# A change to a kernel

A Trainium2 kernel in Tile. Each change is traced through the code before it is run; then its result is given, and at the end why.

## The inputs

From the reference program:

~~~python
kernel_name = 'mk_metaformer_d1_conv_nchw384_9ec653'
~~~

The reference program's inputs, by name, type and shape:

~~~text
x: float32 [8, 384, 32, 32]
L0_conv_ln_w: float32 [384]
L0_conv_ln_b: float32 [384]
L0_conv_in_proj_w: float32 [1536, 384]
L0_conv_conv_w: float32 [768, 3]
L0_conv_conv_b: float32 [768]
L0_conv_x_proj_w: float32 [56, 768]
L0_conv_dt_proj_w: float32 [768, 24]
L0_conv_dt_proj_b: float32 [768]
L0_conv_A_log: float32 [768, 16]
L0_conv_D: float32 [768]
L0_conv_out_proj_w: float32 [384, 768]
L0_conv_mlp_w1: float32 [1536, 384]
L0_conv_mlp_b1: float32 [1536]
L0_conv_mlp_w2: float32 [384, 1536]
L0_conv_mlp_b2: float32 [384]
L0_ffn_W1: float32 [1536, 384]
L0_ffn_b1: float32 [1536]
L0_ffn_W2: float32 [384, 1536]
L0_ffn_b2: float32 [384]
~~~

## The kernel

This version passes the check below. Parts that the changes do not touch are left out, as marked.

~~~python
import heapq
from collections import Counter
from contextlib import ExitStack, contextmanager
import numpy as np
import concourse.bass as bass
import concourse.tile as tile
from concourse import bass_isa, mybir
from concourse._compat import with_exitstack
from concourse.masks import make_identity
F32 = mybir.dt.float32
AF = mybir.ActivationFunctionType
ALU = mybir.AluOpType
AX = mybir.AxisListType
PSUM = bass.MemoryType.PSUM
DRAM = bass.MemoryType.DRAM
P = 128
B, C, L = 8, 384, 1024
KC = C // P
DI = 768
KD = DI // P
NS = 16
R = 24
HID = 1536
KH = HID // P
HK = KH // 2
T = 512
HALVES = [slice(0, T), slice(T, L)]
SQ = 4
DQ = P // SQ
NQUAD = NS // SQ
NJ = DI // DQ
DP = 2 * DQ
NP = DI // DP
G = P // DQ
TG = T // G
POOL_TILES = True
DTC = 3
NUM_GROUPS = 5
GS_B = B // NUM_GROUPS
NQ = NUM_GROUPS * GS_B
assert GS_B == 1
EPS_Q = 1e-05
QB = 128.0
Q_LO, Q_HI = -QB + EPS_Q, QB - EPS_Q
E1, E2 = 1e-06, 1e-05
E_FFN = 1e-05
MM = 0.86
SUMS = 1.2
SIGNAL = 0.1
IDLE = 0.7
PATIENCE = 0.0
SLACK = 1.0
LOAD_TABLE = 1.29
def c_act(n):
    return 0.22 + n * 0.00084
def c_dve(n):
    return 0.14 + n * 0.00105
def c_pool(n):
    return 0.13 + n * 0.0022
class Clock:
    WINDOW, LOW, HIGH = 3.413, 0.4, 0.82
    def __init__(self):
        self.window, self.busy, self.slow = 0, 0.0, True
    def run(self, now, cost):
        while cost > 0:
            while self.window < int(now / self.WINDOW):
                share = self.busy / self.WINDOW
                self.slow = share < self.HIGH if self.slow else share < self.LOW
                self.window, self.busy = self.window + 1, 0.0
            step = min(cost, MM / 2)
            took = step * (1 + self.slow)
            self.busy += min(took, (self.window + 1) * self.WINDOW - now)
            now, cost = now + took, cost - step
        return now
class Ring:
    def __init__(self, make, bufs):
        self.make = make
        self.free = [0.0] * bufs
        self.made, self.taken = Counter(), Counter()
class Piece:
    def __init__(self, ring, lane, shape, name):
        self.ring, self.lane, self.shape, self.name = ring, lane, shape, name
        self.index, self.real = ring.made[lane], None
        ring.made[lane] += 1
        self.left, self.last = 0, 0.0
        self.parts = {}
    def __getitem__(self, part):
        return self, part
class Fixed:
    ring = None
    def __init__(self, real):
        self.real, self.parts = real, {}
    def __getitem__(self, part):
        return self, part
# ... lines 95 to 99 left out
class Plan:
    ENGINES = ("PE", "ACT", "DVE", "POOL", "SP")
    def __init__(self):
        self.ops = []
        self.prio = (0,)
    @contextmanager
    def lane(self, n):
        prio, self.prio = self.prio, (n, *self.prio[1:])
        yield
        self.prio = prio
    def add(self, engine, cost, emit, r=(), w=(), claim=(), table=None, lock=False, size=0):
        op = Op()
        op.engine, op.cost, op.emit, op.table, op.lock = engine, cost, emit, table, lock
        op.size, op.prio = size, (*self.prio, len(self.ops))
        op.next, op.ready, op.tiles = [], 0.0, []
        op.slack = SLACK if self.prio[0] < 0 else 0.0
        deps = set()
        def parts_of(t):
            t, part = t if isinstance(t, tuple) else (t, None)
            if t not in op.tiles:
                op.tiles.append(t)
                if t.ring is not None:
                    t.left += 1
            if part is None:
                if None not in t.parts:
                    t.parts[None] = [None, []]
                return list(t.parts.values())
            if part not in t.parts:
                whole = t.parts.get(None)
                t.parts[part] = [whole[0], list(whole[1])] if whole else [None, []]
            return [t.parts[part]]
        for t in claim:
            t.left += 1
            op.tiles.append(t)
        for t in r:
            for p in parts_of(t):
                if p[0] is not None:
                    deps.add(p[0])
                p[1].append(op)
        for t in w:
            for p in parts_of(t):
                if p[0] is not None:
                    deps.add(p[0])
                deps.update(p[1])
                p[0], p[1] = op, []
        deps.discard(op)
        op.wants = len(deps)
        for d in deps:
            d.next.append(op)
        self.ops.append(op)
        return op
    def run(self):
        cands = {e: [op for op in self.ops if op.engine == e and not op.wants]
                 for e in self.ENGINES}
        free = dict.fromkeys(self.ENGINES, 0.0)
        table, dma_free, clock = None, 0.0, Clock()
        left, scanned = len(self.ops), 0
        def taken_by(op):
            return [t for t in op.tiles if t.ring is not None and t.real is None]
        def start_of(op):
            s, more = op.ready, Counter()
            for t in taken_by(op):
                ring, n = t.ring, more[t.ring]
                if len(ring.free) <= n or t.index != ring.taken[t.lane] + n:
                    return None
                more[ring] += 1
                s = max(s, heapq.nsmallest(n + 1, ring.free)[n] + SIGNAL)
            return s
        def choose(e, now, able):
            able = [op for s, op in able if s <= now]
            if e == "ACT":
                same = [op for op in able if op.table == table and table != "exp"]
                plain = [op for op in able if op.table in (None, "exp")]
                able = same if table is not None and same else plain or able
            if e in ("DVE", "POOL"):
                able = [op for op in able if op.prio[0] > 0 and op.ready <= now - PATIENCE] or [
                    op for op in able if op.prio[0] == 0] or able
            return min(able, key=rank)
        def rank(op):
            lane, b = op.prio[:2]
            if lane <= 0:
                first = (lane, b)
            elif lane in (1, 4, 11, 14):
                first = (1, b) if b <= scanned + 1 else (3, b)
            else:
                first = (2, b)
            return (*first, op.prio[2])
        while left:
            best = None
            for e in self.ENGINES:
                able = [(s, op) for op in cands[e] if (s := start_of(op)) is not None]
                if able:
                    s = max(free[e], min(able, key=lambda a: a[0])[0])
                    if best is None or s < best[0]:
                        best = s, e, able
            now, e, able = best
            op = choose(e, now, able)
            cands[e].remove(op)
            if op.prio[0] == 0:
                scanned = max(scanned, op.prio[1])
            left -= 1
            if e == "PE":
                while now - free[e] > IDLE and self.spare.ring.free[0:] and (
                    self.spare.ring.free[0] + SIGNAL <= free[e]
                ):
# ... lines 205 to 207 left out
                    self.fill()
                    free[e] = clock.run(free[e], MM / 2)
                    heapq.heappush(ring.free, free[e])
            for t in taken_by(op):
                heapq.heappop(t.ring.free)
                t.ring.taken[t.lane] += 1
                t.real = t.ring.make(t.shape, t.name)
            op.emit()
            cost = op.cost
            if op.table is not None and op.table != table:
                cost += LOAD_TABLE
                table = op.table
            if op.lock:
                now = max(now, free["POOL"])
            end = free[e] = clock.run(now, cost) if e == "PE" else now + cost
            if op.lock:
                free["POOL"] = max(free["POOL"], end)
            if e == "SP":
                dma_free = max(dma_free, end + 1.0) + op.size / 370e3
                end = dma_free + 0.9
            for t in op.tiles:
                if t.ring is not None:
                    t.left -= 1
                    t.last = max(t.last, end)
                    if not t.left:
                        heapq.heappush(t.ring.free, t.last)
            for n in op.next:
                n.wants -= 1
                n.ready = max(n.ready, end + n.slack + (0.0 if n.engine == e != "SP" else SIGNAL))
                if not n.wants:
                    cands[n.engine].append(n)
class Layer:
    def __init__(self, ctx, tc, a, out):
        self.tc, self.nc, self.a, self.out = tc, tc.nc, a, out
        self.plan = Plan()
        def pool(name, **kw):
            return ctx.enter_context(tc.tile_pool(name=name, bufs=1, **kw))
        self.const = pool("const")
        sbuf, psum, dram = pool("sbuf"), pool("psum", space=PSUM), pool("dram", space=DRAM)
        def ring(tag, bufs, where=sbuf):
            def make(shape, name):
                return where.tile(shape, F32, tag=tag, name=name, bufs=bufs)
            return Ring(make, bufs)
        self.rings = {
            "front": ring("front", 2), "t_f": ring("t_f", 2), "w_f": ring("w_f", 4),
            "dbc": ring("dbc", 1), "halo": ring("halo", 2),
            "dt_r": ring("dt_r", 3), "dtx_r": ring("dtx_r", 3), "u": ring("u", 6),
            "xr": ring("xr", 1), "zr": ring("zr", 1), "state": ring("state", 1),
            **{f"bc{i}": ring(f"bc{i}", 1) for i in range(2 * NQUAD)},
            "da": ring("da", 2, psum), "y": ring("y", 1, psum),
            "yg": ring("yg", 1), "hid": ring("hid", 2), "t_b": ring("t_b", 1), "w_b": ring("w_b", 4),
            "w6": ring("w6", 2), "res": ring("res", 3),
            "t_n": ring("t_n", 2), "w6_n": ring("w6_n", 2), "small": ring("small", 12),
            "mm": ring("mm", 3, psum), "sq": ring("sq", 2),
            "rstd": ring("rstd", 2),
        }
        def handed(name, shape):
            return Fixed(dram.tile(shape, F32, name=name))
        self.dram = {}
        for b in range(B):
            for name in ("dt", "dtx"):
                self.dram[name, b] = handed(f"{name}_d{b}", [DI, L])
            for name in ("xc", "z", "yg"):
                self.dram[name, b] = handed(f"{name}_d{b}", [NP, P, T])
            self.dram["rows", b] = handed(f"rows_d{b}", [2 * NS, L])
            if b < NQ:
                self.dram["mid", b] = handed(f"mid_d{b}", [C, L])
                self.dram["y1", b] = handed(f"y1_d{b}", [P, KH, L])
        self.bin = {
            "W1": handed("bin_w1", [KH, P, KC, P]), "W2": handed("bin_w2", [KC, P, KH, P]),
        }
        self.constants()
        self.plan.spare = self.piece("mm", [P, T], "spare")
        self.plan.fill = lambda: self.nc.tensor.matmul(
            self.plan.spare.real[:, : 2 * P], self.ones, self.spread[:, :2, :], start=True,
            stop=True,
        )
    def piece(self, ring, shape, name):
        return Piece(self.rings[ring], self.plan.prio[0], shape, name)
    def constants(self):
        nc, a, const = self.nc, self.a, self.const
        self.ones = const.tile([P, P], F32, name="ones")
        nc.vector.memset(self.ones, 1.0)
        ident = const.tile([P, P], F32, name="ident")
        make_identity(nc, ident)
        self.fold = const.tile([P, DQ], F32, name="fold")
        nc.vector.tensor_reduce(
            self.fold, ident.rearrange("p (d n) -> p d n", n=SQ), AX.X, ALU.add
        )
        self.spread = const.tile([P, G, P], F32, name="spread")
        for g in range(G):
            nc.vector.tensor_copy(
                self.spread[:, g, :], ident[:, g * DQ : g * DQ + 1].to_broadcast([P, P])
            )
        self.edge = const.tile([P, KD, 2], F32, name="edge")
        self.eps_m = const.tile([P, 1], F32, name="eps_m")
        nc.vector.memset(self.eps_m, E1 * E2)
        self.eps_f = const.tile([P, 1], F32, name="eps_f")
        nc.vector.memset(self.eps_f, E_FFN)
        def vec(name, k):
            v = const.tile([P, k], F32, name=f"v_{name}")
            nc.scalar.dma_start(v, a[name])
            return v
# ... lines 311 to 315 left out
        self.conv_w = const.tile([P, KD, 3], F32, name="conv_w")
        nc.scalar.dma_start(self.conv_w, a["conv_w"])
        self.a_neg = const.tile([P, NJ * NQUAD], F32, name="a_neg")
# ... lines 319 to 321 left out
        self.x_w = const.tile([P, KD, P], F32, name="x_w")
        nc.scalar.dma_start(self.x_w, a["x_proj_w"])
        self.dt_w = const.tile([P, DI], F32, name="dt_w")
        nc.scalar.dma_start(self.dt_w, a["dt_proj_w"])
    def load(self, to, view, src, r=(), size=0, cost=0.4):
        self.plan.add(
            "SP", cost, lambda: self.nc.sync.dma_start(view(to.real), src), r=r, w=[to],
            size=size,
        )
    def store(self, dst, frm, view, w, size, cost=0.4):
        t = frm[0] if isinstance(frm, tuple) else frm
        self.plan.add(
            "SP", cost, lambda: self.nc.sync.dma_start(dst, view(t.real)), r=[frm], w=w,
            size=size,
        )
    def weights(self, ring, k, src, r=()):
        w = self.piece(ring, [P, k, P], ring)
        self.load(w, lambda t: t, src, r=r, size=4 * P * k * P, cost=0.34)
        return w
    def matmuls(self, p, w, t, k0, n, start, stop, r, claim):
        def emit():
            for k in range(n):
                self.nc.tensor.matmul(
                    p.real, w.real[:, k, :], t.real[:, k0 + k, :],
                    start=start and k == 0, stop=stop and k == n - 1,
                )
        self.plan.add("PE", n * MM, emit, r=[w, *r], w=[p], claim=claim)
    def mm3(self, w, t, r, claim, name):
        p = self.piece("mm", [P, T], name)
        self.matmuls(p, w, t, 0, KC, True, True, r, claim)
        return p
    def act(self, out, in_, func, cost, r, w, table=None, **kw):
        self.plan.add(
            "ACT", cost,
            lambda: self.nc.scalar.activation(out(), in_(), func, **{
                k: v() if callable(v) else v for k, v in kw.items()
            }),
            r=r, w=w, table=table,
        )
    def norm(self, t, eps, scale):
        nc, add = self.nc, self.plan.add
        p_sum = self.piece("mm", [P, T], "p_sum")
        def total():
            for k in range(KC):
                nc.tensor.matmul(
                    p_sum.real, self.ones, t.real[:, k, :], start=(k == 0), stop=(k == KC - 1)
                )
        add("PE", KC * MM, total, r=[t], w=[p_sum])
        add("DVE", c_dve(KC * T), lambda: nc.vector.scalar_tensor_tensor(
            t.real, p_sum.real.unsqueeze(1).to_broadcast([P, KC, T]), -1.0 / C, t.real,
            ALU.mult, ALU.add,
        ), r=[p_sum], w=[t])
# ... lines 374 to 380 left out
            def var(k=k, sq=sq):
                for g in range(G):
                    nc.tensor.matmul(
                        p_var.real[g * DQ : (g + 1) * DQ, :], self.ones[:, :DQ],
                        sq.real[:, g * TG : (g + 1) * TG],
                        start=(k == 0), stop=(k == KC - 1),
                    )
# ... lines 388 to 395 left out
        def spread():
            for g in range(G):
                nc.tensor.matmul(
                    p_r.real[:, g * TG : (g + 1) * TG], self.spread[:, g, :], rstd.real,
                    start=True, stop=True,
                )
        add("PE", MM, spread, r=[rstd], w=[p_r])
        add("DVE", c_dve(KC * T), lambda: nc.vector.tensor_mul(
            t.real, t.real, p_r.real.unsqueeze(1).to_broadcast([P, KC, T])
        ), r=[p_r], w=[t])
    def s1(self, b):
        nc, a, add = self.nc, self.a, self.plan.add
        halo = self.piece("halo", [P, KD, 2], "halo")
        r_t, r_w, r_z, r_x = ("t_n", "w_b", "yg", "hid") if b == 1 else (
            "t_f", "w_f", "front", "front")
        def by_pair(name, half, t):
            d = self.dram[name, b]
            for i in range(2):
                to = d.real[i::2, half * DP : (half + 1) * DP, :].rearrange("k p l -> p k l")
                self.store(
                    to, t, lambda x, i=i: x[i * DP : (i + 1) * DP, :, :], [d[half, i]],
                    4 * DP * KD * T, 0.6,
                )
        def tiled(name, half, t):
            d = self.dram[name, b]
            to = d.real[:, HALVES[half]].rearrange("(k p) l -> p k l", p=P)
            self.store(to, t, lambda x: x, [d[half]], 4 * P * KD * T)
# ... lines 423 to 435 left out
        def gate(half):
# ... lines 437 to 444 left out
            all_z = [z[m] for m in range(KD)]
            self.act(lambda z=z: z.real, lambda z=z: z.real, AF.Silu, c_act(KD * T),
                     r=[], w=all_z, table="silu")
            by_pair("z", half, z[0])
        ts = [normed(half) for half in range(2)]
        for half, cols in enumerate(HALVES):
            t = ts[half]
            xc = self.piece(r_x, [P, KD, T], "xc")
            for m in range(KD):
                w = self.weights(r_w, KC, a["in_proj_w"][m])
                pm = self.mm3(w, t, [t[k] for k in range(KC)], [xc], "p_in")
                tap = [self.conv_w[:, m, j : j + 1] for j in range(3)]
                self.act(
                    lambda m=m, xc=xc: xc.real[:, m, :], lambda pm=pm: pm.real, AF.Identity,
                    c_act(T), r=[pm], w=[xc[m]], bias=self.conv_b[:, m : m + 1], scale=tap[2],
                )
                if half == 0:
                    add("ACT", 0.24, lambda m=m, pm=pm: nc.scalar.copy(
                        halo.real[:, m, :], pm.real[:, T - 2 :]
                    ), r=[pm], w=[halo[m]])
                for s in (1, 2):
                    add("DVE", c_dve(T) + 0.06, lambda m=m, xc=xc, pm=pm, s=s, tap=tap: (
                        nc.vector.scalar_tensor_tensor(
                            xc.real[:, m, s:], pm.real[:, : T - s], tap[2 - s],
                            xc.real[:, m, s:], ALU.mult, ALU.add,
                        )
                    ), r=[pm], w=[xc[m]])
            if half:
                def edge(xc=xc):
                    tmp = self.edge
                    for s in (1, 2):
                        tp = tmp[:, :, :s]
                        w = self.conv_w[:, :, 2 - s : 3 - s].to_broadcast([P, KD, s])
                        nc.vector.tensor_mul(tp, halo.real[:, :, 2 - s :], w)
                        nc.vector.tensor_add(xc.real[:, :, :s], xc.real[:, :, :s], tp)
                add("DVE", 0.7, edge, r=[halo[m] for m in range(KD)],
                    w=[xc[m] for m in range(KD)], lock=True)
            all_m = [xc[m] for m in range(KD)]
            self.act(lambda xc=xc: xc.real, lambda xc=xc: xc.real, AF.Silu, c_act(KD * T),
                     r=[], w=all_m, table="silu")
            by_pair("xc", half, xc[0])
            if half:
                gate(0)
            p_dbc = self.piece("mm", [P, T], "p_dbc")
            def x_proj(xc=xc, p_dbc=p_dbc):
                for k in range(KD):
                    nc.tensor.matmul(
                        p_dbc.real, self.x_w[:, k, :], xc.real[:, k, :],
                        start=(k == 0), stop=(k == KD - 1),
                    )
            dbc = self.piece("dbc", [P, T], "dbc")
            add("PE", KD * MM, x_proj, r=all_m, w=[p_dbc], claim=[dbc])
            add("ACT", 0.59, lambda dbc=dbc, p_dbc=p_dbc: nc.scalar.copy(dbc.real, p_dbc.real),
                r=[p_dbc], w=[dbc])
            d = self.dram["rows", b]
            self.store(d.real[:, cols], dbc, lambda x: x[DTC * DQ :, :], [d[half]],
                       4 * 2 * NS * T)
            dt = self.piece(r_x, [P, KD, T], "dt")
            for k in range(KD):
                i = k % DTC * DQ
                pd = self.piece("mm", [P, T], "p_dt")
                add("PE", MM / 2, lambda i=i, k=k, pd=pd, dbc=dbc: nc.tensor.matmul(
                    pd.real, self.dt_w[i : i + R, k * P : (k + 1) * P], dbc.real[i : i + R, :],
                    start=True, stop=True,
                ), r=[dbc], w=[pd], claim=[dt])
                self.act(
                    lambda k=k, dt=dt: dt.real[:, k, :], lambda pd=pd: pd.real, AF.Identity,
                    c_act(T), r=[pd], w=[dt[k]], bias=self.dt_b[:, k : k + 1],
                )
            self.act(lambda dt=dt: dt.real, lambda dt=dt: dt.real, AF.Softplus, c_act(KD * T),
                     r=[], w=[dt[k] for k in range(KD)], table="softplus")
            for k in range(KD):
                add("POOL", c_pool(T), lambda k=k, xc=xc, dt=dt: nc.gpsimd.tensor_mul(
                    xc.real[:, k, :], xc.real[:, k, :], dt.real[:, k, :]
                ), r=[dt[k]], w=[xc[k]])
            all_dt = [dt[k] for k in range(KD)]
            self.store_all("dt", b, half, dt, all_dt)
            self.store_all("dtx", b, half, xc, all_m)
            if half:
                gate(1)
    def store_all(self, name, b, half, t, parts):
        d = self.dram[name, b]
        to = d.real[:, HALVES[half]].rearrange("(k p) l -> p k l", p=P)
        self.plan.add("SP", 0.4, lambda: self.nc.sync.dma_start(to, t.real), r=parts,
                      w=[d[half]], size=4 * P * KD * T)
    def s2(self, b):
        if b in (0, B - 1):
            state = self.piece("state", [P, NJ * NQUAD], "state")
            for half in range(2):
                self.scan(b, half, state)
        else:
            self.scan(b, None, None)
    def scan(self, b, half, state):
        nc, add = self.nc, self.plan.add
        rows = self.dram["rows", b]
        both = range(2)
        halves = both if half is None else (half,)
        cols = slice(0, L) if half is None else HALVES[half]
        n = cols.stop - cols.start
        wide = L // n
        def load(r, view, src, d, keys, cost):
            self.plan.add("SP", cost, lambda: nc.sync.dma_start(view(r.real), src),
                          r=[d[k] for k in keys], w=[r], size=4 * P * n)
        def quad_rows(i):
            r = self.piece(f"bc{i}", [P, n], f"bc{i}")
            src = rows.real[i * SQ : (i + 1) * SQ, cols].unsqueeze(0).to_broadcast([DQ, SQ, n])
            load(r, lambda t: t, src, rows, halves, 0.53)
            return r
        def rep(name, js):
            r = self.piece(f"{name}_r", [P, wide, n], f"{name}_r")
            d = self.dram[name, b]
            for i, j in enumerate(js):
                src = d.real[j * DQ : (j + 1) * DQ, cols].unsqueeze(1)
                load(r, lambda t, i=i: t[:, i, :], src.to_broadcast([DQ, SQ, n]), d, halves, 0.53)
            return r
        groups = 2 * wide
        per_unit = DQ * groups
        b_q, c_q = {}, {}
        for m in range(DI // per_unit):
            py = self.piece("y", [P, T], "py")
            tiles = [range((2 * m + i) * wide, (2 * m + i + 1) * wide) for i in both]
            dts = [rep("dt", js) for js in tiles]
            dtxs = [rep("dtx", js) for js in tiles]
            for q in range(NQUAD):
                if q not in b_q:
                    b_q[q], c_q[q] = quad_rows(q), quad_rows(NQUAD + q)
                hcs = []
                for i, js in enumerate(tiles):
                    self.scan_tile(
                        hcs, [j * NQUAD + q for j in js], n, dts[i], dtxs[i], b_q[q], c_q[q],
                        state, half, self.on_pool(i, q),
                    )
                def sums(py=py, q=q, hcs=hcs):
                    parts = [
                        (h * DP + i * DQ, hc.real[:, 0, HALVES[h]]) for i, hc in enumerate(hcs)
                        for h in both
                    ] if half is None else [
                        ((2 * i + k) * DQ, hc.real[:, k, :]) for i, hc in enumerate(hcs)
                        for k in both
                    ]
                    for p0, hc in parts:
                        nc.tensor.matmul(
                            py.real[p0 : p0 + DQ, :], self.fold, hc,
                            start=(q == 0), stop=(q == NQUAD - 1),
                        )
                with self.plan.lane(-1):
                    add("PE", SUMS, sums, r=hcs, w=[py])
            def rows_of(name, half=half, m=m):
                if half is None:
                    return [(slice(0, P), m, slice(0, P))]
                mine = slice(half * DP, (half + 1) * DP)
                return [(slice(i * DP, (i + 1) * DP), 2 * m + i, mine) for i in both]
            def unit(name):
                r = self.piece(f"{name[0]}r", [P, T], f"{name[0]}r")
                d = self.dram[name, b]
                keys = [(h, i) for h in halves for i in both]
                for at, pair, its in rows_of(name):
                    self.plan.add("SP", 0.35, lambda at=at, pair=pair, its=its: (
                        nc.sync.dma_start(r.real[at, :], d.real[pair, its, :])
                    ), r=[d[k] for k in keys], w=[r], size=4 * P * n // wide)
                return r
            xr, zr = unit("xc"), unit("z")
            skip = self.d_pair if half is None else self.d_unit
            add("DVE", c_dve(T), lambda m=m, xr=xr, py=py, skip=skip: (
                nc.vector.scalar_tensor_tensor(
                    xr.real, xr.real, skip[:, m : m + 1], py.real, ALU.mult, ALU.add
                )
            ), r=[py], w=[xr])
            add("POOL", c_pool(T), lambda xr=xr, zr=zr: nc.gpsimd.tensor_mul(
                xr.real, xr.real, zr.real
            ), r=[zr], w=[xr])
# ... lines 616 to 620 left out
    def on_pool(self, i, q):
        return POOL_TILES and i == 1 and q % 2 == 1
    def scan_tile(self, hcs, cols, n, dt_r, dtx_r, bq, cq, state, half, on_pool):
        nc, add = self.nc, self.plan.add
        wide = len(cols)
        da, u = self.piece("da", [P, wide, n], "da"), self.piece("u", [P, wide, n], "u")
        hcs.append(u)
        def spread(t):
            t = t.real.unsqueeze(1)
            return t if wide == 1 else t.to_broadcast([P, wide, n])
        for k, col in enumerate(cols):
            self.act(
                lambda k=k: da.real[:, k, :], lambda k=k: dt_r.real[:, k, :], AF.Exp,
                0.26 + n * 0.00084, r=[dt_r], w=[da], table="exp",
                scale=self.a_neg[:, col : col + 1],
            )
        add("POOL", 2.36, lambda: nc.gpsimd.tensor_mul(u.real, dtx_r.real, spread(bq)),
            r=[dtx_r, bq], w=[u])
        to = u if on_pool else da
        for k, col in enumerate(cols):
            add("DVE", 0.13 + n * 0.0021, lambda k=k, col=col: nc.vector.tensor_tensor_scan(
                to.real[:, k, :], da.real[:, k, :], u.real[:, k, :],
                state.real[:, col : col + 1] if half else 0.0, ALU.mult, ALU.add,
            ), r=[da, u] + ([state[cols[0]]] if half else []), w=[to])
# ... lines 645 to 650 left out
            add("POOL", 2.36, lambda: nc.gpsimd.tensor_mul(u.real, u.real, spread(cq)),
                r=[cq], w=[u])
        else:
            add("DVE", 1.21, lambda: nc.vector.tensor_mul(u.real, da.real, spread(cq)),
                r=[da, cq], w=[u])
    def s3(self, b):
        nc, a, add = self.nc, self.a, self.plan.add
        yg_d = self.dram["yg", b]
        for half, cols in enumerate(HALVES):
# ... lines 660 to 674 left out
            for h in range(KH):
# ... lines 676 to 678 left out
                self.act(
                    lambda k=k, g=g: g.real[:, k, :], lambda pm=pm: pm.real,
                    AF.Identity, c_act(T), r=[pm], w=[g[k]], bias=self.mlp_b1[:, h : h + 1],
                )
                if k == HK - 1:
                    self.act(
                        lambda g=g: g.real, lambda g=g: g.real, AF.Gelu, c_act(HK * T),
                        r=[], w=[g[k] for k in range(HK)], table="gelu",
                    )
            for m in range(KC):
                rows = slice(m * P, (m + 1) * P)
                res = self.piece("res", [P, T], "res")
                self.load(res, lambda t: t, a["x"][b, rows, cols], r=[gs[1][0]], size=4 * P * T)
                po = self.mlp_out(lambda i, m=m: a["mlp_w2"][m, i], "w6", gs, [res], "p_o")
                add("DVE", c_dve(T), lambda m=m, res=res, po=po: (
                    nc.vector.scalar_tensor_tensor(
                        res.real, po.real, self.mlp_b2[:, m : m + 1], res.real, ALU.add, ALU.add
                    )
                ), r=[po], w=[res])
                if b < NQ:
                    mid = self.dram["mid", b]
                    self.store(mid.real[rows, cols], res, lambda t: t, [mid[half, m]], 4 * P * T)
                else:
                    self.store(self.out[b, rows, cols], res, lambda t: t, [], 4 * P * T)
    def mlp_out(self, src, ring, gs, claim, name, r=()):
        po = self.piece("mm", [P, T], name)
        for i, g in enumerate(gs):
            w = self.weights(ring, HK, src(i), r=r)
            need = [g[k] for k in range(HK)]
            self.matmuls(po, w, g, 0, HK, i == 0, i == 1, need, claim)
        return po
    def binarise(self, name, kt, n_out):
        nc, add = self.nc, self.plan.add
        gs = n_out // NUM_GROUPS
        used = NUM_GROUPS * gs
        w_d = self.bin[name]
        src = self.a[name].rearrange("(k p) m -> p k m", p=P)
        by_columns = n_out > T
        pieces = [
            (slice(0, kt), slice(i, i + T)) if by_columns else
            (slice(i // T, i // T + KC * T // n_out), slice(0, n_out))
            for i in (range(0, n_out, T) if by_columns else range(0, kt * T, KC * T * T // n_out))
        ]
        def loaded(ks, ms):
            w = self.piece("t_n", [P, ks.stop - ks.start, ms.stop - ms.start], "w")
            self.load(w, lambda t: t, src[:, ks, ms], size=4 * P * KC * T)
            return w
        sums = self.piece("yg", [P, n_out], "sums")
        for ks, ms in pieces:
            w = loaded(ks, ms)
            if ks.start == 0:
                pm = self.piece("mm", [P, ms.stop - ms.start], "p_sums")
            def total(ks=ks, w=w, pm=pm):
                for k in range(ks.start, ks.stop):
                    nc.tensor.matmul(
                        pm.real, self.ones, w.real[:, k - ks.start, :],
                        start=(k == 0), stop=(k == kt - 1),
                    )
            add("PE", (ks.stop - ks.start) * MM, total, r=[w], w=[pm])
            if ks.stop == kt:
                add("ACT", 0.59, lambda ms=ms, pm=pm: nc.scalar.copy(sums.real[:, ms], pm.real),
                    r=[pm], w=[sums])
        mean = self.piece("small", [P, NUM_GROUPS], "mean")
        def means():
            nc.vector.tensor_reduce(
                mean.real, sums.real[:, :used].rearrange("p (g m) -> p g m", g=NUM_GROUPS),
                AX.X, ALU.add,
            )
            nc.vector.tensor_scalar_mul(mean.real, mean.real, 1.0 / (gs * kt * P))
        add("DVE", c_dve(used) + 0.16, means, r=[sums], w=[mean])
        for ks, ms in pieces:
            w = loaded(ks, ms)
            m0, n = ms.start, min(ms.stop, used) - ms.start
            def centre(w=w, m0=m0, n=n):
                for g in range(NUM_GROUPS):
                    lo, hi = max(g * gs - m0, 0), min((g + 1) * gs - m0, n)
                    if lo < hi:
                        wg = w.real[:, :, lo:hi]
                        nc.gpsimd.tensor_scalar_sub(wg, wg, mean.real[:, g : g + 1])
            add("POOL", 2.5, centre, r=[mean], w=[w])
            sgn = self.piece("t_b", [P, ks.stop - ks.start, ms.stop - ms.start], "sgn")
            self.act(lambda sgn=sgn, n=n: sgn.real[:, :, :n], lambda w=w, n=n: w.real[:, :, :n],
                     AF.Sign, c_act(KC * T), r=[w], w=[sgn])
            def ste(w=w, sgn=sgn, m0=m0, n=n):
                wu, su = w.real[:, :, :n], sgn.real[:, :, :n]
                nc.gpsimd.tensor_sub(su, su, wu)
                nc.gpsimd.tensor_add(wu, wu, su)
                if m0 + n == used < n_out:
                    nc.gpsimd.memset(w.real[:, :, n:], 0.0)
            add("POOL", 2 * c_pool(KC * T), ste, r=[sgn], w=[w])
            for m in range(ms.start // P, ms.stop // P):
                self.store(
                    w_d.real[m, :, ks, :], w,
                    lambda t, m=m, m0=m0: t[:, :, m * P - m0 : (m + 1) * P - m0],
                    [w_d[ks.start, m]], 4 * P * (ks.stop - ks.start) * P,
                )
    def quant_scale(self, mx, n):
        nc, add = self.nc, self.plan.add
        m1, m2 = self.piece("small", [P, 1], "m1"), self.piece("small", [P, 1], "m2")
        q = self.piece("small", [P, 3], "q")
        add("DVE", 0.17, lambda: nc.vector.tensor_reduce(m1.real, mx.real, AX.X, ALU.max),
            r=[mx[k] for k in range(n)], w=[m1])
        add("POOL", 0.5, lambda: nc.gpsimd.partition_all_reduce(
            m2.real, m1.real, P, bass_isa.ReduceOp.absmax
        ), r=[m1], w=[m2])
        def scale():
            nc.vector.tensor_scalar_add(m2.real, m2.real, EPS_Q)
            nc.vector.tensor_scalar_mul(q.real[:, 1:2], m2.real, Q_LO / QB)
            nc.vector.tensor_scalar_mul(q.real[:, 2:3], m2.real, Q_HI / QB)
            nc.vector.reciprocal(q.real[:, 0:1], m2.real)
            nc.vector.tensor_scalar_mul(q.real[:, 0:1], q.real[:, 0:1], QB)
        add("DVE", 0.75, scale, w=[m2, q])
        return q
    def clip(self, view, n, parts, q):
        self.plan.add("POOL", 0.13 + n * 0.0009, lambda: self.nc.gpsimd.tensor_scalar(
            view(), view(), q.real[:, 2:3], q.real[:, 1:2], ALU.min, ALU.max
        ), r=[q], w=parts)
    def ffn(self, b):
        nc, add = self.nc, self.plan.add
        y1_d, mid = self.dram["y1", b], self.dram["mid", b]
        mx = self.piece("small", [P, KH * 2], "mx1")
        tn = []
        for half, cols in enumerate(HALVES):
            t = self.piece("t_n", [P, KC, T], "tn")
            src = mid.real[:, cols].rearrange("(k p) l -> p k l", p=P)
            with self.plan.lane(6):
                self.load(t, lambda x: x, src, r=[mid[half, m] for m in range(KC)],
                          size=4 * P * KC * T)
                self.norm(t, self.eps_f, 1.0 / C)
            tn.append(t)
        w_d = self.bin["W1"]
        need = list(w_d.parts)
        for m in range(KH):
            w = self.weights("w_b", KC, w_d.real[m], r=[w_d[p] for p in need if p[1] == m])
            for h, cols in enumerate(HALVES):
# ... lines 814 to 820 left out
                add("DVE", c_dve(T), lambda y=y, k=k: nc.vector.tensor_reduce(
                    mx.real[:, k : k + 1], y.real, AX.X, ALU.max, apply_absolute_value=True
                ), r=[y], w=[mx[k]])
                self.store(y1_d.real[:, m, cols], y, lambda t: t, [y1_d[h, m]], 4 * P * T)
        q1 = self.quant_scale(mx, KH * 2)
        mx2 = self.piece("small", [P, KC * 2], "mx2")
        w_d = self.bin["W2"]
        need = list(w_d.parts)
        y2 = []
        for h, cols in enumerate(HALVES):
            gs = [self.piece("hid", [P, HK, T], "gf") for _ in range(2)]
            for i, g in enumerate(gs):
                parts = [g[k] for k in range(HK)]
                add("SP", 0.45, lambda g=g, i=i, cols=cols: nc.sync.dma_start(
                    g.real, y1_d.real[:, i * HK : (i + 1) * HK, cols]
                ), r=[y1_d[k, m] for k in range(2) for m in range(KH)], w=parts,
                    claim=gs[i:], size=4 * P * HK * T)
                self.clip(lambda g=g: g.real, HK * T, parts, q1)
                self.act(
                    lambda g=g: g.real, lambda g=g: g.real, AF.Gelu, c_act(HK * T),
                    r=[q1], w=parts, table="gelu", scale=lambda: q1.real[:, 0:1],
                )
            yh = self.piece("t_n", [P, KC, T], "y2")
            y2.append(yh)
            for m in range(KC):
                pm = self.mlp_out(
                    lambda i, m=m: w_d.real[m][:, i * HK : (i + 1) * HK, :], "w6_n", gs, [yh], "p_y2",
                    r=[w_d[p] for p in need if p[1] == m],
                )
                self.act(
                    lambda m=m, yh=yh: yh.real[:, m, :], lambda pm=pm: pm.real, AF.Identity,
                    c_act(T), r=[pm], w=[yh[m]], bias=self.b2[:, m : m + 1],
                )
                k = 2 * m + h
                add("DVE", c_dve(T), lambda m=m, yh=yh, k=k: nc.vector.tensor_reduce(
                    mx2.real[:, k : k + 1], yh.real[:, m, :], AX.X, ALU.max,
                    apply_absolute_value=True,
                ), r=[yh[m]], w=[mx2[k]])
        q2 = self.quant_scale(mx2, KC * 2)
        for h, cols in enumerate(HALVES):
            yh = y2[h]
            parts = [yh[m] for m in range(KC)]
            self.clip(lambda yh=yh: yh.real, KC * T, parts, q2)
            for m in range(KC):
                rows = slice(m * P, (m + 1) * P)
                x1 = self.piece("res", [P, T], "x1")
                self.load(x1, lambda x: x, mid.real[rows, cols], r=[mid[h, m], q2],
                          size=4 * P * T)
                add("DVE", c_dve(T), lambda m=m, yh=yh, x1=x1: nc.vector.scalar_tensor_tensor(
                    x1.real, yh.real[:, m, :], q2.real[:, 0:1], x1.real, ALU.mult, ALU.add
                ), r=[q2, yh[m]], w=[x1], lock=True)
                self.store(self.out[b][rows, cols], x1, lambda x: x, [], 4 * P * T)
    def write_down(self):
        plan = self.plan
        for b in range(B):
            plan.prio = (11 if b == 1 else 1, b)
            self.s1(b)
            plan.prio = (0, b)
            self.s2(b)
            if b == 0:
                plan.prio = (5, b)
                self.binarise("W1", KC, HID)
                self.binarise("W2", KH, C)
            plan.prio = (2, b)
            self.s3(b)
            if b < NQ:
                plan.prio = (5, b)
                self.ffn(b)
@with_exitstack
def metaformer(ctx: ExitStack, tc: tile.TileContext, a, out):
    layer = Layer(ctx, tc, a, out)
    layer.write_down()
    with tc.manual_schedule():
        layer.plan.run()
def _laid_out(i):
    def cols(v):
        v = np.asarray(v)
        return v.reshape(-1, P, *v.shape[1:]).swapaxes(0, 1)
    def blocks(w):
        w = np.asarray(w)
        o, k = w.shape
        return w.reshape(o // P, P, k // P, P).transpose(0, 3, 2, 1)
# ... lines 903 to 912 left out
    for k in range(DTC):
        rows[k * DQ : k * DQ + R] = xw[:R]
        a["dt_proj_w"][k * DQ : k * DQ + R] = dw.T
    rows[DTC * DQ :] = xw[R:]
    a["x_proj_w"] = rows.reshape(P, KD, P).transpose(2, 1, 0)
    a["D_pair"] = np.tile(np.asarray(i[c + "D"]).reshape(NP, DP).T, (2, 1))
    w2 = blocks(i[c + "mlp_w2"])
    a["mlp_w2"] = w2.reshape(KC, P, 2, HK, P).swapaxes(1, 2)
    al = np.asarray(i[c + "A_log"]).reshape(NJ, DQ, NQUAD, SQ)
    a["A_log"] = al.transpose(1, 3, 0, 2).reshape(P, NJ * NQUAD)
    for n in ("W1", "W2"):
        a[n] = np.asarray(i[f + n]).T
# ... lines 925 to 927 left out
def kernel(**inputs):
# ... lines 929 to 934 left out
    for name, v in _laid_out(inputs).items():
        arrays[f"in_{name}"] = v
        args[name] = nc.dram_tensor(
            f"in_{name}", v.shape, mybir.dt.from_np(v.dtype), kind="ExternalInput"
        ).ap()
    out = nc.dram_tensor("out", (B, C, L), F32, kind="ExternalOutput").ap()
# ... lines 941 to 945 left out
~~~

## The check

Each version is built for the chip and then run in the instruction-level simulator with its race detector on. The run must end, and the outputs must be finite and agree with the reference within bounds. A version can fail by a data race, a semaphore race, a deadlock, NaN or inf, wrong values, a read of memory that it has not written, or a refusal by the build. The simulator fills memory that was never written with NaN and refuses most reads of bytes that still belong to an earlier tile. Tile gives a tile its slot at its first write; tiles of one tag take their slots in the order in which the code first writes them, while other ready work may be reordered; a deadlock over slots is found when the kernel is built.

## Change 1, to the kernel above

~~~diff
--- before.py
+++ after.py
@@ -45,9 +45,11 @@
 E1, E2 = 1e-06, 1e-05
 E_FFN = 1e-05
 MM = 0.86
-SUMS = 1.2
+SWITCH = 0.34
+BATCH = 1
 SIGNAL = 0.1
 IDLE = 0.7
+EARLY = 2
 PATIENCE = 0.0
 SLACK = 1.0
 LOAD_TABLE = 1.29
@@ -179,6 +181,8 @@
             lane, b = op.prio[:2]
             if lane <= 0:
                 first = (lane, b)
+            elif lane == 7:
+                first = (EARLY, b)
             elif lane in (1, 4, 11, 14):
                 first = (1, b) if b <= scanned + 1 else (3, b)
             else:
@@ -256,8 +260,8 @@
             **{f"bc{i}": ring(f"bc{i}", 1) for i in range(2 * NQUAD)},
             "da": ring("da", 2, psum), "y": ring("y", 1, psum),
             "yg": ring("yg", 1), "hid": ring("hid", 2), "t_b": ring("t_b", 1), "w_b": ring("w_b", 4),
-            "w6": ring("w6", 2), "res": ring("res", 3),
-            "t_n": ring("t_n", 2), "w6_n": ring("w6_n", 2), "small": ring("small", 12),
+            "w6": ring("w6", 2), "w6_n": ring("w6_n", 2), "res": ring("res", 3),
+            "t_n": ring("t_n", 2), "small": ring("small", 12),
             "mm": ring("mm", 3, psum), "sq": ring("sq", 2),
             "rstd": ring("rstd", 2),
         }
@@ -475,10 +479,10 @@
                     for s in (1, 2):
                         tp = tmp[:, :, :s]
                         w = self.conv_w[:, :, 2 - s : 3 - s].to_broadcast([P, KD, s])
-                        nc.vector.tensor_mul(tp, halo.real[:, :, 2 - s :], w)
-                        nc.vector.tensor_add(xc.real[:, :, :s], xc.real[:, :, :s], tp)
-                add("DVE", 0.7, edge, r=[halo[m] for m in range(KD)],
-                    w=[xc[m] for m in range(KD)], lock=True)
+                        nc.gpsimd.tensor_mul(tp, halo.real[:, :, 2 - s :], w)
+                        nc.gpsimd.tensor_add(xc.real[:, :, :s], xc.real[:, :, :s], tp)
+                add("POOL", 0.7, edge, r=[halo[m] for m in range(KD)],
+                    w=[xc[m] for m in range(KD)])
             all_m = [xc[m] for m in range(KD)]
             self.act(lambda xc=xc: xc.real, lambda xc=xc: xc.real, AF.Silu, c_act(KD * T),
                      r=[], w=all_m, table="silu")
@@ -565,6 +569,7 @@
             tiles = [range((2 * m + i) * wide, (2 * m + i + 1) * wide) for i in both]
             dts = [rep("dt", js) for js in tiles]
             dtxs = [rep("dtx", js) for js in tiles]
+            batch = []
             for q in range(NQUAD):
                 if q not in b_q:
                     b_q[q], c_q[q] = quad_rows(q), quad_rows(NQUAD + q)
@@ -574,21 +579,27 @@
                         hcs, [j * NQUAD + q for j in js], n, dts[i], dtxs[i], b_q[q], c_q[q],
                         state, half, self.on_pool(i, q),
                     )
-                def sums(py=py, q=q, hcs=hcs):
-                    parts = [
-                        (h * DP + i * DQ, hc.real[:, 0, HALVES[h]]) for i, hc in enumerate(hcs)
-                        for h in both
-                    ] if half is None else [
-                        ((2 * i + k) * DQ, hc.real[:, k, :]) for i, hc in enumerate(hcs)
-                        for k in both
-                    ]
-                    for p0, hc in parts:
-                        nc.tensor.matmul(
-                            py.real[p0 : p0 + DQ, :], self.fold, hc,
-                            start=(q == 0), stop=(q == NQUAD - 1),
-                        )
+                batch.append((q, hcs))
+                if len(batch) < BATCH:
+                    continue
+                def sums(py=py, batch=batch):
+                    for q, hcs in batch:
+                        parts = [
+                            (h * DP + i * DQ, hc.real[:, 0, HALVES[h]])
+                            for i, hc in enumerate(hcs) for h in both
+                        ] if half is None else [
+                            ((2 * i + k) * DQ, hc.real[:, k, :])
+                            for i, hc in enumerate(hcs) for k in both
+                        ]
+                        for p0, hc in parts:
+                            nc.tensor.matmul(
+                                py.real[p0 : p0 + DQ, :], self.fold, hc,
+                                start=(q == 0), stop=(q == NQUAD - 1),
+                            )
                 with self.plan.lane(-1):
-                    add("PE", SUMS, sums, r=hcs, w=[py])
+                    add("PE", SWITCH + BATCH * MM, sums, r=[hc for _, hcs in batch for hc in hcs],
+                        w=[py])
+                batch = []
             def rows_of(name, half=half, m=m):
                 if half is None:
                     return [(slice(0, P), m, slice(0, P))]
@@ -720,7 +731,7 @@
             for i in (range(0, n_out, T) if by_columns else range(0, kt * T, KC * T * T // n_out))
         ]
         def loaded(ks, ms):
-            w = self.piece("t_n", [P, ks.stop - ks.start, ms.stop - ms.start], "w")
+            w = self.piece("t_b", [P, ks.stop - ks.start, ms.stop - ms.start], "w")
             self.load(w, lambda t: t, src[:, ks, ms], size=4 * P * KC * T)
             return w
         sums = self.piece("yg", [P, n_out], "sums")
@@ -756,16 +767,19 @@
                         wg = w.real[:, :, lo:hi]
                         nc.gpsimd.tensor_scalar_sub(wg, wg, mean.real[:, g : g + 1])
             add("POOL", 2.5, centre, r=[mean], w=[w])
-            sgn = self.piece("t_b", [P, ks.stop - ks.start, ms.stop - ms.start], "sgn")
+            sgn = self.piece("hid", [P, ks.stop - ks.start, ms.stop - ms.start], "sgn")
             self.act(lambda sgn=sgn, n=n: sgn.real[:, :, :n], lambda w=w, n=n: w.real[:, :, :n],
                      AF.Sign, c_act(KC * T), r=[w], w=[sgn])
-            def ste(w=w, sgn=sgn, m0=m0, n=n):
+            def less(w=w, sgn=sgn, n=n):
                 wu, su = w.real[:, :, :n], sgn.real[:, :, :n]
                 nc.gpsimd.tensor_sub(su, su, wu)
+            def plus(w=w, sgn=sgn, m0=m0, n=n):
+                wu, su = w.real[:, :, :n], sgn.real[:, :, :n]
                 nc.gpsimd.tensor_add(wu, wu, su)
                 if m0 + n == used < n_out:
                     nc.gpsimd.memset(w.real[:, :, n:], 0.0)
-            add("POOL", 2 * c_pool(KC * T), ste, r=[sgn], w=[w])
+            add("POOL", c_pool(KC * T), less, r=[w], w=[sgn])
+            add("POOL", c_pool(KC * T), plus, r=[sgn], w=[w])
             for m in range(ms.start // P, ms.stop // P):
                 self.store(
                     w_d.real[m, :, ks, :], w,
@@ -860,15 +874,19 @@
         for h, cols in enumerate(HALVES):
             yh = y2[h]
             parts = [yh[m] for m in range(KC)]
-            self.clip(lambda yh=yh: yh.real, KC * T, parts, q2)
+            self.act(lambda yh=yh: yh.real, lambda yh=yh: yh.real, AF.Identity, c_act(KC * T),
+                     r=[q2], w=parts, scale=lambda: q2.real[:, 0:1])
+            add("POOL", 0.13 + KC * T * 0.0009, lambda yh=yh: nc.gpsimd.tensor_scalar(
+                yh.real, yh.real, Q_HI, Q_LO, ALU.min, ALU.max
+            ), w=parts)
             for m in range(KC):
                 rows = slice(m * P, (m + 1) * P)
                 x1 = self.piece("res", [P, T], "x1")
                 self.load(x1, lambda x: x, mid.real[rows, cols], r=[mid[h, m], q2],
                           size=4 * P * T)
-                add("DVE", c_dve(T), lambda m=m, yh=yh, x1=x1: nc.vector.scalar_tensor_tensor(
-                    x1.real, yh.real[:, m, :], q2.real[:, 0:1], x1.real, ALU.mult, ALU.add
-                ), r=[q2, yh[m]], w=[x1], lock=True)
+                add("POOL", c_pool(T), lambda m=m, yh=yh, x1=x1: nc.gpsimd.tensor_add(
+                    x1.real, x1.real, yh.real[:, m, :]
+                ), r=[yh[m]], w=[x1])
                 self.store(self.out[b][rows, cols], x1, lambda x: x, [], 4 * P * T)
     def write_down(self):
         plan = self.plan
@@ -878,7 +896,7 @@
             plan.prio = (0, b)
             self.s2(b)
             if b == 0:
-                plan.prio = (5, b)
+                plan.prio = (7, b)
                 self.binarise("W1", KC, HID)
                 self.binarise("W2", KH, C)
             plan.prio = (2, b)
~~~

### Trace

**Step 1. Hunks in order.**
1. `SUMS` is replaced by `SWITCH` and `BATCH`, and the rank constant `EARLY` is added.
2. `rank` gains a case for lane 7.
3. The `w6_n` entry moves within the ring dictionary; tag and count are unchanged.
4. `edge` moves from the vector engine to GpSimd, on `self.edge`, `halo`, `conv_w` and `xc`.
5. `sums` takes a list `batch`, and writes `py` in PSUM tag `y`.
6. In `binarise`, `w` moves from `t_n` (2 slots) to `t_b` (1 slot), and `sgn` moves from `t_b` to `hid` (2 slots).
7. `ste` is split into `less` and `plus`.
8. The tail of `ffn` scales on ScalarE, clips with constants, and adds on GpSimd.
9. `binarise` is planned in lane 7 instead of 5.

**Step 2. Names and rank.** Is `SUMS` still used? Its one printed use became `SWITCH + BATCH * MM`, which is 0.34 + 0.86 = 1.2, the old cost. Lane 7 gives `first = (EARLY, b)` = (2, 0), and lane 5 gave `(2, b)` = (2, 0). The rank order is therefore the same, with the plan index as tie-break.

**Step 3. The batched sums.** Does the closure see the right tiles? With `BATCH = 1`, q = 0 appends one pair, the length test 1 < 1 is false, and `sums` binds that list as a default. `batch = []` then rebinds the name and leaves the bound list alone. For q = 0 start is true, for q = 1 and 2 both flags are false, and for q = 3 stop is true. Nothing is left over after q = 3. In the full case p0 takes 0, 64, 32, 96, as before. Each lies in its own 32-partition quadrant, so one start does not clear another's bits (the Trainium skill, PSUM page, states the clearing per bank and quadrant). The read list is the same two `u` pieces. Closed.

**Step 4. `edge` on GpSimd.** Is any operand in PSUM, which GpSimd cannot reach? `halo`, `xc`, `edge` and `conv_w` are all SBUF tiles. Columns 0 and 1 are touched for 6 channel blocks; s = 1 uses halo column 1 with tap 1, and s = 2 uses both columns with tap 0, as before. The plan op reads each `halo[m]` and writes each `xc[m]`, so it follows the two DVE taps per m. `self.edge` is reused by s = 1, s = 2 and later batches, without a plan entry. Tile tracks accesses to the tile itself and inserts the waits, and each core works on its own 16 partitions. Removing `lock` only alters the planner's times.

**Step 5. Shapes in the moved tags.** W1 pieces are `[P, 3, 512]`, 6144 bytes; W2 pieces are `[P, 4, 384]`, also 6144 bytes. `sgn` used `t_b` with these same shapes, so that slot does not grow. `hid` holds `[P, 6, 512]`, 12288 bytes, so `sgn` fits. No space is added.

**Step 6. `less` and `plus`.** `centre` writes w. Sign reads w and writes `sgn`. `less` reads w and writes `sgn`, so it follows Sign. `plus` reads `sgn` and writes w. The last W1 piece has m0 = 1024, used = 1535 and n = 511, so column 511 is zeroed. For W2, gs = 76 and used = 380, so columns 380 to 383 are zeroed in each piece. `w` stays live until its stores and `sgn` until `plus`. No read of unwritten bytes: `sgn` is read only up to n.

**Step 7. The tail of `ffn`.** Does the value change? Before: y clipped to [m·Q_LO/QB, m·Q_HI/QB], then multiplied by QB/m. Now y·(QB/m) is clipped to [Q_LO, Q_HI]. With m > 0 these agree up to rounding. `q2.real[:, 0:1]` is written by `scale`, which the ScalarE op follows through `r=[q2]`. The clip follows through `w=parts`, and each add follows through `r=[yh[m]]`. `x1` comes by load and both inputs are in SBUF. Closed.

**Step 8. Slots: `sgn` against other `hid` users.** Can s1(1) hold one slot for `xc`, need the second for `dt`, and meet `sgn`? `sgn` is taken only when w is already loaded and centred. After that only `less` and `plus` remain, and neither claims a slot, so it is released. `ffn` claims both through `claim=gs[i:]` and then waits for W2 weights, while W2's `sgn` needs `hid`; with `binarise` in lane 7 and `ffn` in lane 5, no shared lane forbids that order. The `gf` loads depend on all of `y1`, hence on the whole s3(0) and the W1 product. W2 conversion depends on inputs only and ranks earlier in plan index. It is a hazard only if conversion is delayed beyond all that.

**Step 9. Slots: the single `t_b` against `yg`.** In the first W1 pass three w pieces pass through `t_b`, each released after its PE sum. `sums` takes `yg` at the first copy. The second-pass load of w does not depend on `mean`, so it may hold `t_b` while `sums` for W2 still wants `yg`. If s3(0) held `yg` while waiting for `t_b`, that would be a cycle. The lines of s3 that name its rings are left out, so its existence is not shown. In time, `binarise` has no input but DRAM weights, and `t_b` is free at the start. s3(0) needs a finished scan half, 48 unit-wide tiles on DVE at about 2.2 microseconds plus products, well over 100 microseconds. Six conversion pieces cost about 10 microseconds of POOL time each. A holder of `yg` from s1(1), namely `z`, does not need `t_b`, so that wait ends.

**Step 10. PSUM slots.** W1 makes three `p_sums`, and `mm` has three slots. If all waited for `yg` the PE would stall, but at the start `yg` is free and `sums` takes it at the first copy. W2 has one `pm` across its three pieces, which leaves two slots for other work. No closed cycle follows.

**Step 11. Weighing.** Arithmetic, operands and written-before-read all close. The riskiest new access is w in the one `t_b` slot with `sgn` in `hid`. It is closed by the rank `(EARLY, b)` and by a conversion that depends only on input weights, so it should finish before s3(0) and `ffn(0)` compete. A planner deadlock remains possible but is not shown. The forecast is a pass.

Verdict before the run: it passes the check (chance of passing: 77 in 100).

### Result

The version passed the check.

## Why change 1 passed

A near version was refused by the build:

~~~text
ValueError: I-5153: Engine Pool is invalid for TensorScalarPtr instruction. Must be DVE. A scalar_tensor_tensor runs only on the Vector engine (DVE), and the compiler refuses the program. Use nc.vector.scalar_tensor_tensor
  line 956, in kernel: metaformer(tc, args, out)
  line 908, in metaformer: layer.plan.run()
  line 219, in run: op.emit()
  line 883, in <lambda>: add("POOL", c_pool(T), lambda m=m, yh=yh, x1=x1: nc.gpsimd.scalar_tensor_tensor(
~~~

From that version to this one:

~~~diff
--- before.py
+++ after.py
@@ -50,5 +50,5 @@
 SIGNAL = 0.1
 IDLE = 0.7
-EARLY = 0.5
+EARLY = 2
 PATIENCE = 0.0
 SLACK = 1.0
@@ -875,5 +875,9 @@
             yh = y2[h]
             parts = [yh[m] for m in range(KC)]
-            self.clip(lambda yh=yh: yh.real, KC * T, parts, q2)
+            self.act(lambda yh=yh: yh.real, lambda yh=yh: yh.real, AF.Identity, c_act(KC * T),
+                     r=[q2], w=parts, scale=lambda: q2.real[:, 0:1])
+            add("POOL", 0.13 + KC * T * 0.0009, lambda yh=yh: nc.gpsimd.tensor_scalar(
+                yh.real, yh.real, Q_HI, Q_LO, ALU.min, ALU.max
+            ), w=parts)
             for m in range(KC):
                 rows = slice(m * P, (m + 1) * P)
@@ -881,7 +885,7 @@
                 self.load(x1, lambda x: x, mid.real[rows, cols], r=[mid[h, m], q2],
                           size=4 * P * T)
-                add("POOL", c_pool(T), lambda m=m, yh=yh, x1=x1: nc.gpsimd.scalar_tensor_tensor(
-                    x1.real, yh.real[:, m, :], q2.real[:, 0:1], x1.real, ALU.mult, ALU.add
-                ), r=[q2, yh[m]], w=[x1])
+                add("POOL", c_pool(T), lambda m=m, yh=yh, x1=x1: nc.gpsimd.tensor_add(
+                    x1.real, x1.real, yh.real[:, m, :]
+                ), r=[yh[m]], w=[x1])
                 self.store(self.out[b][rows, cols], x1, lambda x: x, [], 4 * P * T)
     def write_down(self):
~~~

The most fragile place is the tail of `ffn`, where the residual add moves from the vector engine to GpSimd. The old operation fused two steps, multiplying by `q2.real[:, 0:1]` and adding `x1`. The near version kept `scalar_tensor_tensor` and only changed its engine, and the build refused it at that emit: "Engine Pool is invalid for TensorScalarPtr instruction. Must be DVE". That message states the deciding rule.

This version splits the work. A ScalarE `AF.Identity` with `scale=lambda: q2.real[:, 0:1]` multiplies first. `nc.gpsimd.tensor_scalar` then clips to the constants `Q_HI` and `Q_LO`. What remains is a plain two-input `nc.gpsimd.tensor_add(x1.real, x1.real, yh.real[:, m, :])`, which the build accepts.

The code shows that the value holds. `scale` sets column 0 to QB/m and columns 1 and 2 to m·Q_LO/QB and m·Q_HI/QB, with m positive after `EPS_Q`. Scaling first and clipping to `Q_LO` and `Q_HI` is therefore the same up to rounding.

Order holds too: `r=[q2]` puts the scale after `quant_scale`, `w=parts` chains the clip, and `r=[yh[m]]` chains each add. All operands are in SBUF, which GpSimd needs, since the PSUM page bars it from PSUM.

On a chip. No chip run of this version is shown, and a pass in the simulator leaves that open.

The trace in hindsight. The forecast was right. Step 7 covered the deciding place, showing that scaling before clipping is the same arithmetic up to rounding and that the dependencies are kept. It checked memories, but never asked whether the operation chosen is legal on GpSimd, which is where the near version broke.

Step 9 is false in "48 unit-wide tiles on DVE at about 2.2 microseconds". For b = 0 a half has n = 512 and `wide` = 2, so each of the 48 tiles takes two scans of about 1.21, or 2.41 in plan cost. The total, about 116, still exceeds 100.

Step 9 also rested on left-out lines of s3 and a timing estimate. The pass settles the slot deadlock left open in steps 8, 9 and 11: this version built and ran to the end.

To carry over. When a vector operation moves to GpSimd, check that the instruction itself is allowed there as well as its memories: `scalar_tensor_tensor` is refused on Pool. If the fused operation is split, recheck the value and the dependency of each part.
